# A change to a kernel

A Trainium2 kernel in raw Bass. Each change is traced through the code before it is run; then its result is given, and at the end why.

## The inputs

From the reference program:

~~~python
kernel_name = 'mk_gps_d2_gnn_r64_a6e6fc'
~~~

The reference program's inputs, by name, type and shape:

~~~text
x: float32 [1024, 512]
src: int32 [16384]
dst: int32 [16384]
edge_weight: float32 [16384]
L0_gnn_weight: float32 [512, 512]
L0_mix_ln1_g: float32 [2, 512]
L0_mix_ln1_b: float32 [2, 512]
L0_mix_ln2_g: float32 [2, 512]
L0_mix_ln2_b: float32 [2, 512]
L0_mix_Wq: float32 [2, 512, 512]
L0_mix_bq: float32 [2, 512]
L0_mix_Wk: float32 [2, 512, 512]
L0_mix_bk: float32 [2, 512]
L0_mix_Wv: float32 [2, 512, 512]
L0_mix_bv: float32 [2, 512]
L0_mix_Wo: float32 [2, 512, 512]
L0_mix_bo: float32 [2, 512]
L0_mix_proj: float32 [2, 256, 64]
L0_mix_W1: float32 [2, 512, 2048]
L0_mix_b1: float32 [2, 2048]
L0_mix_W2: float32 [2, 2048, 512]
L0_mix_b2: float32 [2, 512]
L0_ffn_wg: float32 [512, 8]
L0_ffn_bg: float32 [8]
L0_ffn_w1: float32 [8, 512, 1024]
L0_ffn_w3: float32 [8, 512, 1024]
L0_ffn_w2: float32 [8, 1024, 512]
L1_gnn_fc_w: float32 [512, 512]
L1_gnn_fc_b: float32 [512]
L1_gnn_w1_1: float32 [512, 512]
L1_gnn_w2_1: float32 [512, 512]
L1_gnn_b_1: float32 [512]
L1_gnn_w1_2: float32 [512, 512]
L1_gnn_w2_2: float32 [512, 512]
L1_gnn_b_2: float32 [512]
L1_mix_W_v: float32 [512, 512]
L1_mix_W_theta: float32 [512, 512]
L1_ffn_Wa: float32 [3, 160, 160]
L1_ffn_ba: float32 [3, 160]
L1_ffn_Ws: float32 [3, 160, 160]
L1_ffn_bs: float32 [3, 160]
~~~

## The kernel

This version passes the check below. Parts that the changes do not touch are left out, as marked.

~~~python
from contextlib import ExitStack
import math
import numpy as np
import concourse.bass as bass
from concourse import mybir
F32 = mybir.dt.float32
F32R = mybir.dt.float32r
I32 = mybir.dt.int32
U32 = mybir.dt.uint32
ALU = mybir.AluOpType
ACT = mybir.ActivationFunctionType
AX_X = mybir.AxisListType.X
P = 128
N = 1024
D = 512
NT = N // P
NK = D // P
HALF = 512
# ... lines 19 to 23 left out
VW = DH + 1
# ... lines 25 to 33 left out
KERNEL_EPS = 1e-4
NORMALIZER = DH ** -0.25
JITTER = 2.0 * 0.01
# ... lines 37 to 42 stand in the diff
BANKS = 8
def visit_tiles(v):
    return 1 if v % 2 else 2
# ... lines 46 to 61 left out
def job_plan():
    stages = [("xn_T", 8, "AD"), ("gnn_w_T", 4, "AD"), ("hg", 8, "A"), ("edge_T", 1, "D")]
# ... lines 64 to 74 left out
    for v in range(VISITS):
# ... lines 76 to 78 left out
            stages.append((f"hT{v - 1}", 2 * visit_tiles(v - 1), "AD"))
        stages.append((f"u0.{v}", n, "D"))
        if v:
            stages.append((f"down_e{v - 1}", visit_tiles(v - 1), "A"))
        stages.append((f"g1.{v}", n, "A"))
        if v + 1 < VISITS:
            stages.append((f"xT{v + 1}", visit_tiles(v + 1), "AD"))
# ... lines 86 to 97 stand in the diff
        for _ in range(count):
# ... lines 99 to 107 stand in the diff
def gps_network(nc, a, out):
    x_in = a["x"]
    def square(w, col=0):
        return w[:, col:col + D].rearrange("(k p) n -> p k n", p=P)
# ... lines 112 to 167 left out
    with ExitStack() as ctx:
        ctx.enter_context(nc.allow_non_contiguous_dma(reason="short parameter vectors laid out as columns"))
        def sem(name):
            return ctx.enter_context(nc.semaphore(name))
        top = [(nc.sbuf_base + 63) // 64 * 64]
        def region(nbytes):
            at = top[0]
            top[0] += (nbytes + 63) // 64 * 64
            assert top[0] <= nc.sbuf_usable_end, (top[0], nc.sbuf_usable_end)
            return at
        def place(name, shape, dtype=F32, at=None):
            size = 4
            for s in shape[1:]:
                size *= s
            return nc.alloc_sbuf_tensor_at(name, shape, dtype, offset=region(size) if at is None else at)
        X = place("X", [P, NT, D])
        at_a = region(2 * 4 * 4096)
        op_a = place("op_a", [P, 2, 4096], F32R, at_a)
        kd = place("kd", [P, 2, NT, NBF], F32, at_a)
        o_tok = place("o_tok", [P, NT, D], F32, at_a + 4 * 4096)
        at_b = region(2 * 4 * 4096)
        op_b = place("op_b", [P, 2, 4096], F32R, at_b)
        q_T = place("q_T", [P, NK, N], F32, at_b)
# ... lines 191 to 202 stand in the diff
        zero = place("zero", [P, 4096], F32, at_v)
        key_row = place("key_row", [P, EB, P], F32, at_v)
        w_row = place("w_row", [P, EB, P], F32, at_v + 2048)
        same = place("same", [P, EB, P], F32, at_v + 4096)
        picked = place("picked", [P, EB, P], F32, at_v + 6144)
        edge_int = place("edge_int", [P, 2, P], I32, at_v + 8192)
        edge_f = place("edge_f", [P, 5, P], F32, at_v + 10240)
        at_e = region(4 * 4 * 4 * P)
# ... lines 211 to 216 left out
        ident = place("ident", [P, P])
# ... lines 218 to 270 left out
        h_op = place("h_op", [P, 2, 2, EF], F32R, at_a + 4 * 4096)
        x_op = place("x_op", [P, 2, 2, 2, D], F32R, at_b)
        x_slot = place("x_slot", [P, 2, 2, D], F32, at_b + 4 * 4096)
        y_slot = place("y_slot", [P, 2, 2, D], F32, at_b + 4 * 6144)
        y_got = place("y_got", [P, 2 * NT, D], F32, at_b)
        w_g = place("w_g", [P, 2, BLK], F32R, at_g)
# ... lines 277 to 289 stand in the diff
        u = place("u", [P, 2, NT, 4], F32, at_v + 12928)
        cnt16 = place("cnt16", [P, 2, 16], F32, at_v + 13184)
        masks = place("masks", [P, 6, NT], F32, at_v + 13312)
        onehot = place("onehot", [P, 2, NT, 16], F32, at_v + 13568)
        PS = ctx.enter_context(nc.psum_tensor("PS", [P, BANKS, HALF], F32))
        job_full = sem("job_full")
        job_act = sem("job_act")
        job_done = sem("job_done")
# ... lines 298 to 307 left out
        nibble_loaded = sem("nibble_loaded")
# ... lines 309 to 344 left out
        y_stored = [sem("y_stored0"), sem("y_stored1")]
        gathered = [sem(f"gathered{t}") for t in range(NT)]
        copied = sem("copied")
# ... lines 348 to 353 stand in the diff
        ROWS = ["bv0", "bo0", "b20", "bv1", "bo1", "b21", "fc_b", "b_1", "b_2"]
        row_src = {"fc_b": a["L1_gnn_fc_b"], "b_1": a["L1_gnn_b_1"], "b_2": a["L1_gnn_b_2"]}
        for l in range(DEPTH):
# ... lines 357 to 368 left out
        def _(sp):
# ... lines 370 to 399 left out
            for r in range(first_l1):
                load(r)
                if r == store_at:
                    for t in range(NT):
                        sp.wait_ge(job_act, ACTS[JOB["hg"] + t])
# ... lines 405 to 442 left out
        def _(pe):
            def bank(n):
                return PS[:, n % BANKS, :]
            def open_job(n):
                if n >= BANKS and "D" in WHO[n - BANKS]:
                    pe.wait_ge(job_done, DONES[n - BANKS])
                elif n >= BANKS:
                    pe.wait_ge(job_act, ACTS[n - BANKS])
            def evacuated(stage, count):
                n = JOB[stage] + count - 1
                if "D" in WHO[n]:
                    pe.wait_ge(job_done, DONES[n])
                else:
                    pe.wait_ge(job_act, ACTS[n])
            def split_mm(ps, lhs_hi, lhs_lo, rhs_hi, rhs_lo, start, stop):
                pe.matmul(ps, lhs_hi, rhs_hi, start=start, stop=False)
                pe.matmul(ps, lhs_hi, rhs_lo, start=False, stop=False)
                return pe.matmul(ps, lhs_lo, rhs_hi, start=False, stop=stop)
# ... lines 461 to 739 left out
            weight_transpose("fc_T", "l1_fc")
            evacuated("fc_T", 4)
            for t in range(NT):
                token_job(JOB["h"] + t, op_a, slot_of["l1_fc"] % SLOTS, t)
            for c in range(2):
# ... lines 745 to 750 stand in the diff
                    w_wait(f"cnt{g}.{t // 2}")
                    table_job(JOB[f"agg{g}"] + t, op_b, slot_of[f"cnt{g}.{t // 2}"] % SLOTS, t % 2)
                for c in range(2):
                    evacuated(f"agg{g}", 8)
# ... lines 755 to 759 left out
                for t in range(NT):
                    n = JOB[f"rst{g}"] + t
                    open_job(n)
                    token_mms(n, op_b, slot_of[f"gw1.{g}"] % SLOTS, t, True, False)
                    token_mms(n, op_a, slot_of[f"gw2.{g}"] % SLOTS, t, False, True).then_inc(job_full, 1)
            pe.wait_ge(u_ready, 1)
            for j in range(4):
# ... lines 767 to 811 stand in the diff
                return PS[:, n % BANKS, :]
            def ask_row(name, after_job):
                if after_job is not None:
                    act.wait_ge(job_done, DONES[after_job])
                act.dma_start(rowv[:, row_at[name] % 3, :], row_src[name].partition_broadcast(P)).then_inc(row_loaded[row_at[name] % 3], 16)
            def split_hi(name):
                s = slot_of[name]
                if s >= SLOTS:
                    act.wait_ge(job_full, slot_last_job[slot_order[s - SLOTS]] + 1)
# ... lines 821 to 823 left out
                act.activation(W[:, s % SLOTS, 0, :], raw[:, raw_no[name] % 2, :], ACT.Copy).then_inc(hi_done, 1)
# ... lines 825 to 828 left out
            def hi_transposed(stage, op, scale=1.0, bias=0.0):
                for c in range(2):
                    for j in range(NK):
                        n = JOB[stage] + 4 * c + j
                        act.wait_ge(job_full, n + 1)
                        dst = op[:, 0, j * N + c * HALF:j * N + (c + 1) * HALF]
                        if scale is None:
                            act.activation(dst, bank(n), ACT.Identity, scale=bias[0][:, j:j + 1], bias=bias[1][:, j:j + 1])\
                               .then_inc(job_act, 1)
                        else:
                            act.activation(dst, bank(n), ACT.Copy).then_inc(job_act, 1)
            def hi_slot(stage, name):
                s = slot_of[name]
                if s >= SLOTS:
                    act.wait_ge(job_full, slot_last_job[slot_order[s - SLOTS]] + 1)
                for k in range(NK):
                    n = JOB[stage] + k
                    act.wait_ge(job_full, n + 1)
                    act.activation(W[:, s % SLOTS, 0, k * D:(k + 1) * D], bank(n), ACT.Copy).then_inc(job_act, 1)
# ... lines 848 to 864 left out
            for t in range(NT):
                n = JOB["hg"] + t
                act.wait_ge(job_full, n + 1)
                act.activation(G[:, t, :], bank(n), ACT.Copy).then_inc(job_act, 1)
            for c in range(2):
                ln_sqrt(3 + c, c)
            for l in range(DEPTH):
# ... lines 872 to 875 left out
                act.activation(proj[DH:P, 1, :], bank(n)[DH:P, 0:NBF], ACT.Copy, scale=NORMALIZER).then_inc(job_act, 1)
                split_hi(f"wk{l}")
                for i, (x, dst) in enumerate((("q", q_T), ("k", k_T))):
                    for j in range(8):
# ... lines 880 to 882 left out
                        act.activation(dst[:, m, c * HALF:(c + 1) * HALF], bank(n), ACT.Identity,
                                       bias=colv[:, l, 8 + 4 * i + m:9 + 4 * i + m]).then_inc(job_act, 1)
# ... lines 885 to 888 left out
                    act.activation(dexp[:, i, :, :].rearrange("p t h -> p (t h)"), bank(n)[:, 0:NT * HEADS], ACT.Exp,
                                   scale=-1.0).then_inc(job_act, 1)
# ... lines 891 to 893 left out
                act.activation(vsum[:, :, 0:DH], bank(n).rearrange("p (h d) -> p h d", h=HEADS), ACT.Copy).then_inc(job_act, 1)
                for hp in range(HEADS // 2):
                    s = f"{l}.{hp}"
                    for t in range(NT):
                        n = JOB["kd" + s] + t
                        act.wait_ge(job_full, n + 1)
                        act.activation(kd[:, :, t, :], bank(n).rearrange("p (h m) -> p h m", h=2), ACT.Copy).then_inc(job_act, 1)
                    def query_exp(t):
                        n = JOB["qd" + s] + t
                        act.wait_ge(job_done, DONES[n])
# ... lines 904 to 907 left out
                    for h in range(2):
                        act.activation(kd[:, h, :, :], kd[:, h, :, :], ACT.Exp, bias=nkmax[:, h:h + 1]).then_inc(kexp_done, 1)
# ... lines 910 to 913 left out
                    act.activation(csum[:, :, :].rearrange("p h d -> p (h d)"), bank(n)[:, 0:2 * VW], ACT.Copy).then_inc(job_act, 1)
# ... lines 915 to 919 left out
                for fb in range(MLP):
                    for j in range(8):
# ... lines 922 to 924 left out
                        act.activation(G[:, j, :], bank(n), ACT.Gelu, bias=colv[:, l, 24 + m:25 + m]).then_inc(job_act, 1)
# ... lines 926 to 940 left out
            for h in range(2):
                act.wait_ge(job_full, JOB["up1.3"] + 8)
                raw_wait(act, f"hg{h}")
                act.activation(op_a[:, 0, h * BLK:(h + 1) * BLK], raw[:, raw_no[f"hg{h}"] % 2, :], ACT.Copy).then_inc(hi_done, 1)
# ... lines 945 to 957 left out
            def released(b):
# ... lines 959 to 961 left out
                else:
                    stage = f"down_e{v}" if which == "w2" else f"{'g' if which == 'w1' else 'u'}{fb}.{v}"
                    act.wait_ge(job_full, JOB[stage] + visit_tiles(v))
            def block_to_hi(b):
# ... lines 966 to 974 left out
                act.activation(ring_w[b % RING][:, 0, :], ring_raw[b % RING], ACT.Copy).then_inc(block_hi, 1)
            def x_hi(v):
                for i in range(visit_tiles(v)):
                    n = JOB[f"xT{v}"] + i
                    act.wait_ge(job_full, n + 1)
                    act.activation(x_op[:, v % 2, i, 0, :], bank(n), ACT.Copy).then_inc(job_act, 1)
            def gelu_half(v, fb):
                for i in range(visit_tiles(v)):
                    n = JOB[f"g{fb}.{v}"] + i
                    act.wait_ge(job_full, n + 1)
                    act.activation(h_tok[:, v % 2, i, fb * D:(fb + 1) * D], bank(n), ACT.Gelu).then_inc(job_act, 1)
                block_to_hi(BLOCK_AT[v, "w1", fb] + RING)
            def h_hi(v):
                for i in range(visit_tiles(v)):
                    for j in range(FB):
                        n = JOB[f"hT{v}"] + FB * i + j
                        act.wait_ge(job_full, n + 1)
                        act.activation(h_op[:, i, 0, j * D:(j + 1) * D], bank(n), ACT.Copy).then_inc(job_act, 1)
            def y_out(v):
# ... lines 994 to 997 left out
                for i in range(k):
                    n = JOB[f"down_e{v}"] + i
                    act.wait_ge(job_full, n + 1)
                    act.activation(y_slot[:, v % 2, i, :], bank(n), ACT.Copy).then_inc(job_act, 1)
                block_to_hi(BLOCK_AT[v, "w2", 1] + RING)
                act.wait_ge(job_act, ACTS[JOB[f"down_e{v}"] + k - 1])
# ... lines 1004 to 1026 left out
            act.wait_ge(job_done, DONES[n])
            act.activation(norm[:, :], norm[:, :], ACT.Sqrt).then_inc(achain, 1)
            hi_slot("wv_T", "l1_wv")
            for t in range(NT):
                n = JOB["xwv"] + t
                act.wait_ge(job_full, n + 1)
                act.activation(xwv[:, t, :], bank(n), ACT.Copy).then_inc(job_act, 1)
            hi_slot("wth_T", "l1_wth")
            for t in range(NT):
                n = JOB["theta"] + t
                act.wait_ge(job_full, n + 1)
                act.activation(theta[:, t, :], bank(n), ACT.Copy).then_inc(job_act, 1)
            hi_slot("kv", "kv")
            n = JOB["mean"]
            act.wait_ge(job_full, n + 1)
            act.activation(mean_row[:, :], bank(n), ACT.Copy, scale=1.0 / N).then_inc(job_act, 1)
            hi_slot("fc_T", "l1_fc")
# ... lines 1044 to 1049 stand in the diff
                split_hi(f"cnt{g}.3")
                split_hi(f"gw1.{g}")
                split_hi(f"gw2.{g}")
                hi_transposed(f"f_T{g}", op_b)
                if g == 0:
                    split_hi("cnt1.0")
                    split_hi("cnt1.1")
                    split_hi("cnt1.2")
# ... lines 1058 to 1073 stand in the diff
                return PS[:, n % BANKS, :]
            count = [0]
            def link(ins, loop=0):
                count[0] += 1
                ins.then_inc(dchain, 1)
                dve.wait_ge(dchain, count[0] + loop)
            def layer_norm(i, c, dst):
                for q in range(4):
                    ins = dve.bn_stats(stats[:, q, :], X[:, 4 * c + q, :])
                link(ins)
                for q in range(4):
                    ins = dve.bn_aggr(mv[:, 4 * c + q, :], stats[:, q, :])
                ins.then_inc(var_ready, 1)
                dve.wait_ge(std_ready, i)
                link(dve.reciprocal(rstd[:, 4 * c:4 * c + 4], sd[:, 4 * c:4 * c + 4]))
                for q in range(4):
                    t = 4 * c + q
                    ins = dve.tensor_scalar(dst[:, t, :], X[:, t, :], mv[:, t, 0:1], rstd[:, t:t + 1], ALU.subtract, ALU.mult)
                ins.then_inc(ln_ready, 1)
            def lo_transposed(stage, op, gb=None):
                for c in range(2):
                    for j in range(NK):
                        n = JOB[stage] + 4 * c + j
                        at = slice(j * N + c * HALF, j * N + (c + 1) * HALF)
                        if gb is not None:
                            dve.wait_ge(job_act, ACTS[n])
                            link(dve.tensor_scalar(tmp[:, j % 2, :], bank(n), gb[0][:, j:j + 1], gb[1][:, j:j + 1], ALU.mult, ALU.add))
                            dve.tensor_tensor(op[:, 1, at], tmp[:, j % 2, :], op[:, 0, at].bitcast(F32), ALU.subtract).then_inc(job_done, 1)
                        else:
                            dve.wait_ge(job_act, ACTS[n])
                            dve.tensor_tensor(op[:, 1, at], bank(n), op[:, 0, at].bitcast(F32), ALU.subtract).then_inc(job_done, 1)
            def lo_slot(stage, name):
                s = slot_of[name] % SLOTS
                for k in range(NK):
                    n = JOB[stage] + k
                    at = slice(k * D, (k + 1) * D)
                    dve.wait_ge(job_act, ACTS[n])
                    dve.tensor_tensor(W[:, s, 1, at], bank(n), W[:, s, 0, at].bitcast(F32), ALU.subtract).then_inc(job_done, 1)
            def row_wait(name):
                dve.wait_ge(row_loaded[row_at[name] % 3], 16 * (row_at[name] // 3 + 1))
            def edge_batch(b):
# ... lines 1115 to 1124 left out
                for i in range(2):
                    ins = dve.scalar_tensor_tensor(out=batch[:, 2 + i, :], in0=keycols[:, i, cs], scalar=trash[:, :],
                                                   in1=batch[:, 1, :], op0=ALU.subtract, op1=ALU.mult)
                link(ins)
                for i in range(2):
                    ins = dve.tensor_scalar(edge_ix[:, i, cs], batch[:, 2 + i, :], trash[:, :], None, ALU.add)
                ins.then_inc(edge_ready, 1)
# ... lines 1132 to 1138 left out
            for i in range(2):
                ins = dve.tensor_copy(edge_f[:, i, :], edge_int[:, i, :])
            link(ins)
            for i in range(2):
                ins = dve.scalar_tensor_tensor(out=edge_f[:, 2 + i, :], in0=edge_f[:, 1 - i, :], scalar=float(N),
                                               in1=edge_f[:, i, :], op0=ALU.mult, op1=ALU.add)
            ins.then_inc(keys_ready, 1)
# ... lines 1146 to 1151 left out
            for l in range(DEPTH):
                lo_transposed(f"y_T{l}", op_a, (colv[:, l, 0:4], colv[:, l, 4:8]))
                for i, (x, src) in enumerate((("q", q_T), ("k", k_T))):
                    for j in range(8):
                        n = JOB[f"{x}{l}"] + j
                        at = src[:, j // 2, (j % 2) * HALF:(j % 2 + 1) * HALF]
                        dve.wait_ge(job_act, ACTS[n])
# ... lines 1159 to 1162 left out
                for t in range(NT):
                    n = JOB[f"v{l}"] + t
                    dve.wait_ge(job_full, n + 1)
                    if t == 0:
                        dve.wait_ge(job_act, ACTS[JOB[f"dk{l}"]])
# ... lines 1168 to 1171 left out
                for hp in range(HEADS // 2):
                    s = f"{l}.{hp}"
                    for t in range(NT):
                        n = JOB["kd" + s] + t
                        dve.wait_ge(job_act, ACTS[n])
                        dve.tensor_reduce(kmax[:, :, t], bank(n).rearrange("p (h m) -> p h m", h=2), AX_X, ALU.max)\
                            .then_inc(job_done, 1)
                    dve.wait_ge(job_done, DONES[JOB["kd" + s] + 7])
                    dve.tensor_reduce(kmaxp[:, 0, :], kmax[:, :, :], AX_X, ALU.max).then_inc(kmax_ready, 1)
                    for t in range(NT):
# ... lines 1182 to 1187 left out
                        dve.tensor_tensor(G[:, t, :].rearrange("p (h m) -> p h m", h=2), bank(n).rearrange("p (h m) -> p h m", h=2),
                                          nqmax[:, t, :].unsqueeze(2).to_broadcast([P, 2, NBF]), ALU.add).then_inc(job_done, 1)
# ... lines 1190 to 1196 left out
                    def normalise(t):
                        n = JOB[("o_a" if t < 4 else "o_b") + s] + t % 4
                        dve.wait_ge(job_full, n + 1)
                        for h in range(2):
                            ins = dve.scalar_tensor_tensor(out=num[:, t % 2, h, :], in0=bank(n)[:, h * VW:(h + 1) * VW],
# ... lines 1202 to 1211 left out
                    for h in range(2):
                        ins = dve.tensor_tensor(ctx_sb[:, 2 * h:2 * h + 2, :], bank(n)[:, 2 * h * VW:2 * (h + 1) * VW].rearrange("p (m d) -> p m d", m=2),
# ... lines 1214 to 1328 left out
            past, base = slot_all[:, 0, :, :], slot_all[:, 1, :, :]
# ... lines 1330 to 1372 left out
            def x_lo(v):
                for i in range(visit_tiles(v)):
                    n = JOB[f"xT{v}"] + i
                    dve.wait_ge(job_act, ACTS[n])
                    dve.tensor_tensor(x_op[:, v % 2, i, 1, :], bank(n), x_op[:, v % 2, i, 0, :].bitcast(F32), ALU.subtract)\
                       .then_inc(job_done, 1)
            def h_lo(v):
                for i in range(visit_tiles(v)):
                    for j in range(FB):
                        n = JOB[f"hT{v}"] + FB * i + j
                        at = slice(j * D, (j + 1) * D)
                        dve.wait_ge(job_act, ACTS[n])
                        dve.tensor_tensor(h_op[:, i, 1, at], bank(n), h_op[:, i, 0, at].bitcast(F32), ALU.subtract).then_inc(job_done, 1)
            def gated(v, fb):
                for i in range(visit_tiles(v)):
                    n = JOB[f"u{fb}.{v}"] + i
                    at = slice(fb * D, (fb + 1) * D)
                    dve.wait_ge(job_act, ACTS[JOB[f"g{fb}.{v}"] + i])
# ... lines 1391 to 1427 left out
            for t in range(NT):
                n = JOB["xkv"] + t
                dve.wait_ge(job_full, n + 1)
                if t == 0:
                    dve.wait_ge(job_act, ACTS[JOB["mean"]])
# ... lines 1433 to 1441 left out
            dve.wait_ge(job_done, DONES[JOB["h"] + 7])
            def scaled_by_norm():
                for t in range(NT):
                    at = slice(t * D, (t + 1) * D)
                    link(dve.tensor_scalar(op_b[:, 0, at], G[:, t, :], norm[:, t:t + 1], None, ALU.mult))
# ... lines 1447 to 1453 stand in the diff
                    n = JOB[f"agg{g}"] + t
                    dve.wait_ge(job_full, n + 1)
                    dve.tensor_scalar(G[:, t, :], bank(n), norm[:, t:t + 1], 0.9, ALU.mult, ALU.mult).then_inc(job_done, 1)
# ... lines 1457 to 1459 left out
                for t in range(NT):
# ... lines 1461 to 1468 left out
                    dve.wait_ge(job_done, DONES[n])
# ... lines 1470 to 1478 left out
            link(dve.tensor_scalar(nibv[:, 2, :, :], nibv[:, 0, :, :], 0.0, None, ALU.is_gt))
            for pos in range(2):
# ... lines 1481 to 1487 stand in the diff
            link(dve.tensor_tensor(masks[:, 3, :], masks[:, 0, :], masks[:, 1, :], ALU.mult))
            link(dve.tensor_tensor(masks[:, 4, :], masks[:, 0, :], masks[:, 3, :], ALU.subtract))
            link(dve.tensor_tensor(masks[:, 4, :], masks[:, 4, :], masks[:, 2, :], ALU.mult))
            link(dve.tensor_tensor(masks[:, 5, :], masks[:, 3, :], masks[:, 4, :], ALU.add))
# ... lines 1492 to 1511 stand in the diff
            link(dve.tensor_scalar(yf, yf, -ROUNDER, None, ALU.add))
            for p in range(2):
                y3 = yo[:, p, :, :, :].rearrange("p b t o -> p b (t o)")
                mk = masks[:, 3 + p, :].unsqueeze(2).to_broadcast([P, NT, 2])
                for pos in range(2):
                    ins = dve.tensor_tensor(yo[:, p, pos, :, :], yo[:, p, pos, :, :], mk, ALU.mult)
# ... lines 1518 to 1520 left out
            for pos in range(2):
                ins = dve.tensor_tensor(onehot[:, pos, :, :], cnt16[:, 1, :].unsqueeze(1).to_broadcast([P, NT, 16]),
                                        yo[:, 0, pos, :, 0].unsqueeze(2).to_broadcast([P, NT, 16]), ALU.is_equal)
            link(ins)
            for pos in range(2):
                ins = dve.tensor_tensor(onehot[:, pos, :, :], onehot[:, pos, :, :],
# ... lines 1527 to 1537 left out
        def _(pool):
            count = [0]
            def link(ins):
                count[0] += 1
                ins.then_inc(pchain, 1)
                pool.wait_ge(pchain, count[0])
            def lo(name):
# ... lines 1545 to 1552 left out
                pool.tensor_tensor(lo_at, raw[:, r % 2, :], hi_at.bitcast(F32), ALU.subtract).then_inc(lo_done, 1)
# ... lines 1554 to 1682 left out
            def gcn_scale(g, which):
# ... lines 1684 to 1690 left out
                link(pool.tensor_scalar(lower[:, :], ident[:, :], (1.0 - beta) * by, 1.0, ALU.mult, ALU.mult))
                for k in range(NK):
                    at = slice(k * D + k * P, k * D + (k + 1) * P)
                    ins = pool.tensor_tensor(raw[:, r % 2, at], raw[:, r % 2, at], lower[:, :], ALU.add)
# ... lines 1695 to 1710 stand in the diff
            for g in range(2):
                for q in range(4):
                    lo(f"cnt{g}.{q}")
                gcn_scale(g, 1)
# ... lines 1715 to 1722 stand in the diff
    from concourse import mybir as _mybir
    from concourse.bass_utils import run_bass_kernel_spmd as _run
    nc = _bacc.Bacc("TRN2", target_bir_lowering=False, num_devices=1)
# ... lines 1726 to 1734 left out
~~~

## The check

Each version is built for the chip and then run in the instruction-level simulator with its race detector on. The run must end, and the outputs must be finite and agree with the reference within bounds. A version can fail by a data race, a semaphore race, a deadlock, NaN or inf, wrong values, a read of memory that it has not written, or a refusal by the build. The simulator fills memory that was never written with NaN and refuses most reads of bytes that still belong to an earlier tile.

## Change 1, to the kernel above

~~~diff
--- before.py
+++ after.py
@@ -37,6 +37,8 @@
 GE = 160
 GE_LO = GE - P
 RESULT, OUT_LO, CARRY = 100, 128, 160
+STEPS = 4
+W1_COLS = 5 * P + 2 * P + 3 * 4
 ROUNDER = 1.5 * 2.0 ** 23
 BLK = 2048
 SLOTS = 3
@@ -86,12 +88,19 @@
         stages.append((f"u1.{v}", n, "D"))
     stages += [(f"hT{VISITS - 1}", 2 * visit_tiles(VISITS - 1), "AD"), (f"down_e{VISITS - 1}", visit_tiles(VISITS - 1), "A")]
     stages += [("x3_T", 8, "AD"), ("deg", 1, "D"), ("wv_T", 4, "AD"), ("xwv", 8, "A"), ("wth_T", 4, "AD"), ("theta", 8, "A"),
-               ("kv", 4, "AD"), ("mean", 1, "A"), ("xkv", 8, "D"), ("fc_T", 4, "AD"), ("h", 8, "D"), ("h_T", 8, "AD")]
+               ("kv", 4, "AD"), ("mean", 1, "A"), ("xkv", 8, "D"), ("fc_T", 4, "AD"), ("h", 8, "D"), ("h_T", 8, "AD"),
+               ("w0_T", 1, "A"), ("w1_T", 2, "AD")]
     for g in range(2):
         stages += [(f"agg{g}", 8, "D"), (f"f_T{g}", 8, "AD"), (f"rst{g}", 8, "D")]
-    stages += [("u_T", 4, "D"), ("w1_T", 2, "D")]
-    for i in range(8):
-        stages += [(f"alu{i}", 4, "A"), (f"alu_out{i}", 1, "D")]
+    stages.append(("u_T", 4, "D"))
+    for i in range(STEPS + 2):
+        if i < STEPS:
+            stages.append((f"alu_in{i}", 3, "A"))
+        if 0 < i <= STEPS:
+            stages.append((f"alu_mid{i - 1}", 3, "A"))
+        if i > 1:
+            stages.append((f"alu_out{i - 2}", 1, "D"))
+    stages.append(("alu_T", 1, "D"))
     first, who, acts, dones = {}, [], [], []
     for name, count, engines in stages:
         first[name] = len(who)
@@ -99,9 +108,10 @@
             who.append(engines)
             acts.append((acts[-1] if acts else 0) + ("A" in engines))
             dones.append((dones[-1] if dones else 0) + ("D" in engines))
-    first["alu"] = first["alu0"]
     return first, who, acts, dones
 JOB, WHO, ACTS, DONES = job_plan()
+SPLIT_ORDER = [(0, 0)] + [(layer, i + 1 - layer) for i in range(STEPS - 1) for layer in (0, 1)] + [(1, STEPS - 1)]
+SPLITS = {at: i + 1 for i, at in enumerate(SPLIT_ORDER)}
 class Block:
     def __init__(self, name, kind, source, last_job):
         self.name, self.kind, self.source, self.last_job = name, kind, source, last_job
@@ -191,12 +201,12 @@
         k_T = place("k_T", [P, NK, N], F32, at_b + 4 * 4096)
         xwv = place("xwv", [P, NT, D], F32, at_b)
         theta = place("theta", [P, NT, D], F32, at_b + 4 * 4096)
-        h1 = place("h1", [P, 4, HALF], F32, at_a)
-        h2 = place("h2", [P, 4, HALF], F32, at_a + 4 * 4 * HALF)
-        u_T = place("u_T", [4, 2, N], F32, at_b)
+        h_full = place("h_full", [P, 2, 2, 3, HALF], F32, at_a)
+        h_split = place("h_split", [P, 2, 2, 5, HALF], F32R, at_a + 4 * 12 * HALF)
         at_g = region(4 * NT * D)
         G = place("G", [P, NT, D], F32, at_g)
-        W = place("W", [P, SLOTS, 2, BLK], F32R)
+        at_w = region(4 * SLOTS * 2 * BLK)
+        W = place("W", [P, SLOTS, 2, BLK], F32R, at_w)
         raw = place("raw", [P, 2, BLK])
         at_v = region(4 * NT * HEADS * VW)
         V = place("V", [P, NT, HEADS, VW], F32, at_v)
@@ -277,13 +287,20 @@
         raw_e = place("raw_e", [P, BLK], F32, at_e)
         raw_v = place("raw_v", [P, BLK], F32, at_v + 8192)
         mean_row = place("mean_row", [P, D], F32, at_v)
-        w0_T = place("w0_T", [4, 2, GE], F32, at_v + 2048)
-        wn_a = place("wn_a", [P, 2, GE], F32, at_v + 4096)
-        wn_b = place("wn_b", [GE_LO, 2, GE], F32, at_v + 5632)
-        w1_T = place("w1_T", [P, 2, 2, GE], F32, at_v + 7168)
-        w2_T = place("w2_T", [P, 2, 2, 2], F32, at_v + 9792)
-        b_hid = place("b_hid", [P, 2, 2, 2], F32, at_v + 9856)
-        b_out = place("b_out", [P, 2, 2], F32, at_v + 9920)
+        w1_T = place("w1_T", [P, 2, W1_COLS], F32R, at_v + 2048)
+        w0_T = place("w0_T", [12, 3 * P], F32R, at_v + 8448)
+        w0_raw = place("w0_raw", [P, 3, 4], F32, at_v + 9984 - 48)
+        w1_a = place("w1_a", [P, 2, 2 * P], F32, at_e + 4096)
+        w1_r = place("w1_r", [P, 3 * P], F32, at_e + 6144)
+        w2_n = place("w2_n", [4, 3 * P], F32, at_e)
+        w0_hi = place("w0_hi", [P, 3, 4], F32R, at_e + 7680)
+        w0_n = place("w0_n", [P, 3, 12], F32, at_e + 7744)
+        b_hid = place("b_hid", [P, 2, 3], F32, at_e + 7936)
+        b_out = place("b_out", [P, 2, 2], F32, at_e + 7968)
+        u_T = place("u_T", [12, 2, N], F32R, at_w)
+        y_T = place("y_T", [2 * GE_LO, N], F32, at_w + 4 * 2 * BLK)
+        u_hi = place("u_hi", [P, 2, NT, 4], F32R, at_w + 2 * 4 * 2 * BLK)
+        u_st = place("u_st", [P, 2, NT, 12], F32, at_w + 2 * 4 * 2 * BLK + 256)
         yo = place("yo", [P, 2, 2, NT, 2], F32, at_v + 9984)
         nib = place("nib", [P, NT, 4, 16], F32, at_v + 10496)
         nibv = place("nibv", [P, 3, NT, 4], F32, at_v + 12544)
@@ -348,6 +365,10 @@
         xs_ready = sem("xs_ready")
         deg_read = sem("deg_read")
         u_ready = sem("u_ready")
+        nibble_zeroed = sem("nibble_zeroed")
+        w0_ready = sem("w0_ready")
+        h_split_dve = sem("h_split_dve")
+        h_split_pool = sem("h_split_pool")
         out_ready = sem("out_ready")
         out_stored = sem("out_stored")
         block = ctx.enter_context(nc.Block())
@@ -745,6 +766,23 @@
                 evacuated("h", 8)
                 for j in range(NK):
                     transpose_job(JOB["h_T"] + 4 * c + j, G, c, j)
+            pe.wait_ge(w0_ready, 1)
+            n = JOB["w0_T"]
+            open_job(n)
+            for m in range(3):
+                mm = pe.transpose(bank(n)[0:12, m * P:(m + 1) * P], w0_n[:, m, :], ident[:, :])
+            mm.then_inc(job_full, 1)
+            n = JOB["w1_T"]
+            open_job(n)
+            for q in range(4):
+                mm = pe.transpose(bank(n)[:, q * P:(q + 1) * P], w1_a[:, q // 2, (q % 2) * P:(q % 2 + 1) * P], ident[:, :])
+            mm.then_inc(job_full, 1)
+            open_job(n + 1)
+            for q in range(3):
+                pe.transpose(bank(n + 1)[:, q * P:(q + 1) * P], w1_r[:, q * P:(q + 1) * P], ident[:, :])
+            for q in range(3):
+                mm = pe.transpose(bank(n + 1)[:, 3 * P + 4 * q:3 * P + 4 * q + 4], w2_n[:, q * P:(q + 1) * P], ident[0:4, 0:4])
+            mm.then_inc(job_full, 1)
             for g in range(2):
                 pe.wait_ge(xs_ready, g + 1)
                 for t in range(NT):
@@ -767,45 +805,57 @@
                 n = JOB["u_T"] + j
                 open_job(n)
                 for q in range(4):
-                    mm = pe.transpose(bank(n)[0:4, q * P:(q + 1) * P], u[:, j // 2, 4 * (j % 2) + q, :], ident[:, :])
+                    mm = pe.transpose(bank(n)[0:12, q * P:(q + 1) * P], u_st[:, j // 2, 4 * (j % 2) + q, :], ident[:, :])
                 mm.then_inc(job_full, 1)
-            pe.wait_ge(nibble_loaded, 16 * PARAMS_NIBBLE)
-            for p in range(2):
-                n = JOB["w1_T"] + p
+            evacuated("u_T", 4)
+            def layer_job(n, m, layer, i):
+                hi = lambda s: h_split[:, layer, i % 2, s, :]
+                both = h_split[:, layer, i % 2, 4, :]
+                rest = h_split[0:2 * GE_LO, layer, i % 2, 4, :]
                 open_job(n)
-                pe.transpose(bank(n)[:, 0:P], wn_a[:, p, 0:P], ident[:, :])
-                pe.transpose(bank(n)[:, P:GE], wn_b[:, p, 0:P], ident[0:GE_LO, 0:GE_LO])
-                pe.transpose(bank(n)[0:GE_LO, GE:GE + P], wn_a[:, p, P:GE], ident[:, :])
-                pe.transpose(bank(n)[0:GE_LO, GE + P:2 * GE], wn_b[:, p, P:GE], ident[0:GE_LO, 0:GE_LO])\
-                    .then_inc(job_full, 1)
-            evacuated("w1_T", 2)
-            for i in range(8):
-                p, pos, c = i // 4, i // 2 % 2, i % 2
-                base = JOB["alu"] + 5 * i
-                b2 = 2 * (i % 2)
-                tok = slice(c * HALF, (c + 1) * HALF)
-                open_job(base)
-                pe.matmul(bank(base), w0_T[:, p, 0:P], u_T[:, pos, tok], start=True, stop=True).then_inc(job_full, 1)
-                open_job(base + 1)
-                pe.matmul(bank(base + 1)[0:GE_LO, :], w0_T[:, p, P:GE], u_T[:, pos, tok], start=True, stop=True)\
-                    .then_inc(job_full, 1)
-                pe.wait_ge(job_act, ACTS[base + 1])
-                for m, rows_m in ((0, slice(0, P)), (1, slice(P, GE))):
-                    n = base + 2 + m
-                    M = rows_m.stop - rows_m.start
+                for s in range(2):
+                    cols = s * 2 * P
+                    if m == s:
+                        at, r_at, M = slice(cols, cols + P), slice(cols + P, cols + 2 * P), P
+                    elif m == 2:
+                        at, r_at, M = slice(4 * P + s * P, 4 * P + (s + 1) * P), slice(6 * P, 7 * P), P
+                    elif m == 3:
+                        at, r_at, M = slice(7 * P + 4 * s, 7 * P + 4 * s + 4), slice(7 * P + 8, 7 * P + 12), 4
+                    else:
+                        continue
+                    split_mm(bank(n)[0:M, :], w1_T[:, 0, at], w1_T[:, 1, at], hi(2 * s), hi(2 * s + 1), s == 0 or m == s, False)
+                pe.matmul(bank(n)[0:M, :], w1_T[:, 0, r_at], both, start=False, stop=False)
+                pe.matmul(bank(n)[0:M, :], w1_T[0:2 * GE_LO, 1, r_at], rest, start=False, stop=True).then_inc(job_full, 1)
+            def alu_in(i):
+                for m in range(3):
+                    n = JOB[f"alu_in{i}"] + m
                     open_job(n)
-                    pe.matmul(bank(n)[0:M, :], w1_T[:, p, 0, rows_m], h1[:, b2, :], start=True, stop=False)
-                    pe.matmul(bank(n)[0:M, :], w1_T[0:GE_LO, p, 1, rows_m], h1[0:GE_LO, b2 + 1, :], start=False, stop=True)\
-                        .then_inc(job_full, 1)
-                pe.wait_ge(job_act, ACTS[base + 3])
-                n = base + 4
-                open_job(n)
-                for q in range(4):
-                    at = slice(q * P, (q + 1) * P)
-                    pe.matmul(bank(n)[:, 2 * q:2 * q + 2], h2[:, b2, at], w2_T[:, p, 0, :], start=True, stop=False)
-                    mm = pe.matmul(bank(n)[:, 2 * q:2 * q + 2], h2[0:GE_LO, b2 + 1, at], w2_T[0:GE_LO, p, 1, :],
-                                   start=False, stop=True)
-                mm.then_inc(job_full, 1)
+                    pe.matmul(bank(n), w0_T[:, m * P:(m + 1) * P], u_T[:, i // 2, (i % 2) * HALF:(i % 2 + 1) * HALF],
+                              start=True, stop=True).then_inc(job_full, 1)
+            def split_wait(layer, i):
+                pe.wait_ge(h_split_dve, SPLITS[layer, i])
+                pe.wait_ge(h_split_pool, SPLITS[layer, i])
+            def alu_mid(i):
+                split_wait(0, i)
+                for m in range(3):
+                    layer_job(JOB[f"alu_mid{i}"] + m, m, 0, i)
+            def alu_out(i):
+                split_wait(1, i)
+                layer_job(JOB[f"alu_out{i}"], 3, 1, i)
+            for i in range(STEPS + 2):
+                if i < STEPS:
+                    alu_in(i)
+                if 0 < i <= STEPS:
+                    alu_mid(i - 1)
+                if i > 1:
+                    alu_out(i - 2)
+            evacuated(f"alu_out{STEPS - 1}", 1)
+            n = JOB["alu_T"]
+            open_job(n)
+            for t in range(NT):
+                mm = pe.transpose(bank(n)[:, t * 2 * GE_LO:(t + 1) * 2 * GE_LO], y_T[:, t * P:(t + 1) * P],
+                                  ident[0:2 * GE_LO, 0:2 * GE_LO])
+            mm.then_inc(job_full, 1)
         @block.scalar
         def _(act):
             def bank(n):
@@ -1044,6 +1094,13 @@
             split_hi("cnt0.0")
             split_hi("cnt0.1")
             hi_transposed("h_T", op_a)
+            n = JOB["w0_T"]
+            act.wait_ge(job_full, n + 1)
+            act.activation(w0_T[:, :], bank(n)[0:12, 0:3 * P], ACT.Copy).then_inc(job_act, 1)
+            for i, (at, cols) in enumerate(((0, 4 * P), (4 * P, 3 * P + 12))):
+                n = JOB["w1_T"] + i
+                act.wait_ge(job_full, n + 1)
+                act.activation(w1_T[:, 0, at:at + cols], bank(n)[:, 0:cols], ACT.Copy).then_inc(job_act, 1)
             for g in range(2):
                 if g == 0:
                     split_hi("cnt0.2")
@@ -1058,16 +1115,16 @@
                 else:
                     ln_sqrt(LN1 + 4, 0)
                     ln_sqrt(LN1 + 5, 1)
-            for i in range(8):
-                p = i // 4
-                base = JOB["alu"] + 5 * i
-                b2 = 2 * (i % 2)
-                for layer, dst in ((0, h1), (1, h2)):
-                    for m, M in ((0, P), (1, GE_LO)):
-                        n = base + 2 * layer + m
-                        act.wait_ge(job_full, n + 1)
-                        act.activation(dst[0:M, b2 + m, :], bank(n)[0:M, :], ACT.Relu, bias=b_hid[0:M, p, layer, m:m + 1])\
-                            .then_inc(job_act, 1)
+            def relu(stage, i, layer):
+                for m in range(3):
+                    n = JOB[f"{stage}{i}"] + m
+                    act.wait_ge(job_full, n + 1)
+                    act.activation(h_full[:, layer, i % 2, m, :], bank(n), ACT.Relu, bias=b_hid[:, layer, m:m + 1]).then_inc(job_act, 1)
+            for i in range(STEPS + 1):
+                if i < STEPS:
+                    relu("alu_in", i, 0)
+                if i:
+                    relu("alu_mid", i - 1, 1)
         @block.vector
         def _(dve):
             def bank(n):
@@ -1447,7 +1504,17 @@
                     ins = dve.scalar_tensor_tensor(out=op_b[:, 1, at], in0=G[:, t, :], scalar=norm[:, t:t + 1],
                                                    in1=op_b[:, 0, at].bitcast(F32), op0=ALU.mult, op1=ALU.subtract)
                 ins.then_inc(xs_ready, 1)
+            dve.wait_ge(nibble_loaded, 16 * PARAMS_NIBBLE)
+            link(dve.tensor_copy(w0_hi[:, :, :], w0_raw[:, :, :]))
+            dve.tensor_copy(w0_n[:, :, 0:4], w0_hi[:, :, :].bitcast(F32))
+            dve.tensor_copy(w0_n[:, :, 4:8], w0_hi[:, :, :].bitcast(F32))
+            dve.tensor_tensor(w0_n[:, :, 8:12], w0_raw[:, :, :], w0_hi[:, :, :].bitcast(F32), ALU.subtract).then_inc(w0_ready, 1)
             lo_transposed("h_T", op_a)
+            for i, (at, cols) in enumerate(((0, 4 * P), (4 * P, 3 * P + 12))):
+                n = JOB["w1_T"] + i
+                dve.wait_ge(job_act, ACTS[n])
+                dve.tensor_tensor(w1_T[:, 1, at:at + cols], bank(n)[:, 0:cols], w1_T[:, 0, at:at + cols].bitcast(F32), ALU.subtract)\
+                   .then_inc(job_done, 1)
             for g in range(2):
                 scaled_by_norm()
                 for t in range(NT):
@@ -1481,7 +1548,14 @@
                 dve.tensor_tensor(u[:, pos, :, 0], nibv[:, 1, :, pos], nibv[:, 2, :, pos], ALU.mult)
                 dve.tensor_tensor(u[:, pos, :, 1], nibv[:, 1, :, 2 + pos], nibv[:, 2, :, 2 + pos], ALU.mult)
                 ins = dve.tensor_copy(u[:, pos, :, 2:4], G[:, :, 105:107])
+            link(ins)
+            link(dve.tensor_copy(u_hi[:, :, :, :], u[:, :, :, :]))
+            for pos in range(2):
+                dve.tensor_copy(u_st[:, pos, :, 0:4], u_hi[:, pos, :, :].bitcast(F32))
+                dve.tensor_tensor(u_st[:, pos, :, 4:8], u[:, pos, :, :], u_hi[:, pos, :, :].bitcast(F32), ALU.subtract)
+                ins = dve.tensor_copy(u_st[:, pos, :, 8:12], u_hi[:, pos, :, :].bitcast(F32))
             ins.then_inc(u_ready, 1)
+            dve.memset(y_T[:, :], 0.0)
             for i in range(3):
                 ins = dve.tensor_scalar(masks[:, i, :], G[:, :, i], 0.5, None, ALU.is_gt)
             link(ins)
@@ -1492,20 +1566,34 @@
             for j in range(4):
                 n = JOB["u_T"] + j
                 dve.wait_ge(job_full, n + 1)
-                dve.tensor_copy(u_T[:, j // 2, (j % 2) * HALF:(j % 2 + 1) * HALF], bank(n)[0:4, :]).then_inc(job_done, 1)
+                dve.tensor_copy(u_T[:, j // 2, (j % 2) * HALF:(j % 2 + 1) * HALF], bank(n)[0:12, :]).then_inc(job_done, 1)
+            def alu_split(layer, i):
+                n = JOB[f"alu_mid{i}" if layer else f"alu_in{i}"]
+                for s in range(2):
+                    dve.wait_ge(job_act, ACTS[n + s])
+                    full, hi, lo = h_full[:, layer, i % 2, s, :], h_split[:, layer, i % 2, 2 * s, :], h_split[:, layer, i % 2, 2 * s + 1, :]
+                    link(dve.tensor_copy(hi, full))
+                    ins = dve.tensor_tensor(lo, full, hi.bitcast(F32), ALU.subtract)
+                ins.then_inc(h_split_dve, 1)
+            for i in range(STEPS + 2):
+                if i < STEPS:
+                    alu_split(0, i)
+                if 0 < i <= STEPS:
+                    alu_split(1, i - 1)
+                if i > 1:
+                    n = JOB[f"alu_out{i - 2}"]
+                    pos, c = (i - 2) // 2, (i - 2) % 2
+                    dve.wait_ge(job_full, n + 1)
+                    dve.tensor_copy(y_T[GE_LO * pos:GE_LO * pos + 4, c * HALF:(c + 1) * HALF], bank(n)[0:4, :]).then_inc(job_done, 1)
+            n = JOB["alu_T"]
+            dve.wait_ge(job_full, n + 1)
             for p in range(2):
-                n = JOB["w1_T"] + p
-                dve.wait_ge(job_full, n + 1)
-                dve.tensor_copy(w1_T[:, p, 0, :], bank(n)[:, 0:GE])
-                dve.tensor_copy(w1_T[0:GE_LO, p, 1, :], bank(n)[0:GE_LO, GE:2 * GE]).then_inc(job_done, 1)
-            for i in range(8):
-                p, pos, c = i // 4, i // 2 % 2, i % 2
-                base = JOB["alu"] + 5 * i
-                n = base + 4
-                dve.wait_ge(job_full, n + 1)
-                dve.tensor_tensor(yo[:, p, pos, 4 * c:4 * c + 4, :], bank(n)[:, 0:8].rearrange("p (t o) -> p t o", o=2),
-                                  b_out[:, p, :].unsqueeze(1).to_broadcast([P, 4, 2]), ALU.add).then_inc(job_done, 1)
-            dve.wait_ge(job_done, DONES[JOB["alu"] + 39])
+                for pos in range(2):
+                    at = GE_LO * pos + 2 * p
+                    ins = dve.tensor_tensor(yo[:, p, pos, :, :], bank(n).rearrange("p (t r) -> p t r", t=NT)[:, :, at:at + 2],
+                                            b_out[:, p, :].unsqueeze(1).to_broadcast([P, NT, 2]), ALU.add)
+            ins.then_inc(job_done, 1)
+            dve.wait_ge(job_done, DONES[n])
             yf = yo[:, :, :, :, :].rearrange("p a b t o -> p (a b t o)")
             link(dve.tensor_scalar(yf, yf, 0.0, 15.0, ALU.max, ALU.min))
             link(dve.tensor_scalar(yf, yf, ROUNDER, None, ALU.add))
@@ -1695,16 +1783,32 @@
                 ins.then_inc(scaled, 1)
             lo_wait(pool, len(STREAM) - 3)
             lo_wait(pool, len(STREAM) - 2)
+            for tile in (w1_a, w1_r, w2_n):
+                ins = pool.memset(tile[(slice(None),) * len(tile.shape)], 0.0)
+            link(ins)
             for p, (w, b) in enumerate((("L1_ffn_Wa", "L1_ffn_ba"), ("L1_ffn_Ws", "L1_ffn_bs"))):
+                at = p * GE_LO
                 with nc.allow_non_contiguous_dma(reason="a few hundred numbers"):
                     for i, col in enumerate((0, 35)):
-                        pool.dma_start(w0_T[2 * i:2 * i + 2, p, :], a[w][0, :, col:col + 2].rearrange("o c -> c o")).then_inc(nibble_loaded, 16)
-                    pool.dma_start(wn_a[:, p, :], a[w][1, 0:P, :]).then_inc(nibble_loaded, 16)
-                    pool.dma_start(wn_b[:, p, :], a[w][1, P:GE, :]).then_inc(nibble_loaded, 16)
-                    for k, (i0, i1) in enumerate(((0, P), (P, GE))):
-                        pool.dma_start(w2_T[0:i1 - i0, p, k, :], a[w][2, RESULT:RESULT + 2, i0:i1].rearrange("o i -> i o")).then_inc(nibble_loaded, 16)
+                        pool.dma_start(w0_raw[:, p, 2 * i:2 * i + 2], a[w][0, 0:P, col:col + 2]).then_inc(nibble_loaded, 16)
+                        for twice in (0, 2 * GE_LO):
+                            pool.dma_start(w0_raw[twice + at:twice + at + GE_LO, 2, 2 * i:2 * i + 2], a[w][0, P:GE, col:col + 2])\
+                                .then_inc(nibble_loaded, 16)
+                    pool.dma_start(w1_a[:, p, 0:P], a[w][1, 0:P, 0:P]).then_inc(nibble_loaded, 16)
+                    pool.dma_start(w2_n[2 * p:2 * p + 2, p * P:(p + 1) * P], a[w][2, RESULT:RESULT + 2, 0:P]).then_inc(nibble_loaded, 16)
+                    for twice in (0, 2 * GE_LO):
+                        rest = slice(twice + at, twice + at + GE_LO)
+                        pool.dma_start(w1_a[:, p, P + twice + at:P + twice + at + GE_LO], a[w][1, 0:P, P:GE]).then_inc(nibble_loaded, 16)
+                        pool.dma_start(w1_r[rest, p * P:(p + 1) * P], a[w][1, P:GE, 0:P]).then_inc(nibble_loaded, 16)
+                        for again in (0, 2 * GE_LO):
+                            pool.dma_start(w1_r[rest, 2 * P + again + at:2 * P + again + at + GE_LO], a[w][1, P:GE, P:GE])\
+                                .then_inc(nibble_loaded, 16)
+                        pool.dma_start(w2_n[2 * p:2 * p + 2, 2 * P + twice + at:2 * P + twice + at + GE_LO],
+                                       a[w][2, RESULT:RESULT + 2, P:GE]).then_inc(nibble_loaded, 16)
                         for layer in range(2):
-                            pool.dma_start(b_hid[0:i1 - i0, p, layer, k:k + 1], a[b][layer, i0:i1].rearrange("(i o) -> i o", o=1)).then_inc(nibble_loaded, 16)
+                            pool.dma_start(b_hid[rest, layer, 2:3], a[b][layer, P:GE].rearrange("(i o) -> i o", o=1)).then_inc(nibble_loaded, 16)
+                    for layer in range(2):
+                        pool.dma_start(b_hid[:, layer, p:p + 1], a[b][layer, 0:P].rearrange("(i o) -> i o", o=1)).then_inc(nibble_loaded, 16)
                     pool.dma_start(b_out[:, p, :], a[b][2, RESULT:RESULT + 2].partition_broadcast(P)).then_inc(nibble_loaded, 16)
             pool.iota(cnt16[:, 0, :], [[-1, 16]], base=16, channel_multiplier=0, allow_small_or_imprecise_dtypes=True)
             link(pool.iota(cnt16[:, 1, :], [[1, 16]], base=0, channel_multiplier=0, allow_small_or_imprecise_dtypes=True))
@@ -1715,8 +1819,17 @@
                 lo(f"gw1.{g}")
                 gcn_scale(g, 2)
                 lo(f"gw2.{g}")
+            def rest_split(layer, i):
+                n = JOB[f"alu_mid{i}" if layer else f"alu_in{i}"] + 2
+                full, both = h_full[:, layer, i % 2, 2, :], h_split[:, layer, i % 2, 4, :]
+                low = slice(2 * GE_LO, P)
+                pool.wait_ge(job_act, ACTS[n])
+                link(pool.tensor_copy(both, full))
+                pool.tensor_tensor(both[low, :], full[low, :], both[low, :].bitcast(F32), ALU.subtract).then_inc(h_split_pool, 1)
+            for layer, i in SPLIT_ORDER:
+                rest_split(layer, i)
 PARAMS_MIX = 7 * DEPTH + 2
-PARAMS_NIBBLE = 2 * 11
+PARAMS_NIBBLE = 2 * 25
 def kernel(**inputs):
     import numpy as _np
     import concourse.bacc as _bacc
~~~

### Trace

1. The hunks in order.
- Constants: STEPS = 4 and W1_COLS = 640 + 256 + 12 = 908.
- Job plan: w0_T (1, A) is added and w1_T (2, AD) moves before agg; u_T (4, D); alu_in, alu_mid and alu_out are pipelined; alu_T is added; SPLIT_ORDER is new.
- Placement: h_full and h_split in at_a/at_b; u_T, y_T, u_hi and u_st over W; w1_T, w0_T and w0_raw in at_v; small staging tiles in at_e.
- Semaphores: nibble_zeroed, w0_ready, h_split_dve, h_split_pool.
- PE: weight transposes, 12-row u_T, layer_job, alu_T.
- ACT: w0_T and w1_T hi copies, the relu pipeline.
- DVE: w0_n, w1_T lo, u_st, splits, y_T.
- Pool: memsets, 50 nibble DMAs, rest_split.

2. Nibble DMA count. Per p: w0_raw takes 2*(1 + 2) = 6, w1_a 1, w2_n 1; each of two `twice` trips has 1 + 1 + 2 + 1 + 2 = 7, so 14; b_hid 2, b_out 1. The total is 25, which matches `PARAMS_NIBBLE = 2 * 25`. DVE waits for all of it; `w0_ready` carries that to PE. nibble_zeroed is never waited on, so it is harmless.

3. Are the staged tiles fully written? w0_raw columns 0 and 1 get 128 partitions each; column 2 gets partitions 0, 32, 64 and 96 by 32s. w1_a, w1_r and w2_n are zeroed, with `link(ins)` before the DMAs. b_hid column 2 is covered the same way.

4. Sizes in at_e (4*4*4*128 = 8192 bytes). w2_n 0–1536; w1_a 4096–6144; w1_r 6144–7680; w0_hi 7680–7728; w0_n 7744–7888; b_hid 7936–7960; b_out 7968–7984. Nothing overlaps. Other tenants of at_e in the left-out lines are not judged.

5. Sizes at at_a. h_full is 2*2*3*512*4 = 24576 bytes; h_split starts there and is 40960 bytes, ending at 65536. at_a and at_b are 32768 each and adjacent, so the end is exact. They overlay op_a and op_b, last read by rst1 on PE; ACT first writes after a job_full of alu_in0, which is later on PE, and matmuls complete in program order.

6. Sizes over W. One slot is 2*2048*4 = 16384 bytes. u_T is 8192 in slot 0, y_T 4096 in slot 1, and u_hi (256) and u_st (768) in slot 2. PE's last read of W is rst1, whose results feed the G columns that u is built from. That closes the reuse.

7. Sizes in at_v. Do w1_T and w0_T fit side by side? `w1_T = place("w1_T", [P, 2, W1_COLS], F32R, at_v + 2048)` takes 2*908*4 = 7264 bytes, so 2048 to 9312. `w0_T = place("w0_T", [12, 3 * P], F32R, at_v + 8448)` takes 1536 bytes, 8448 to 9984. They overlap for 864 bytes, 8448–9312, on partitions 0–11. `place` with `at` given makes no space check.

8. Which elements? The second half of w1_T starts at 2048 + 3632 = 5680. Byte 8448 is (8448 - 5680)/4 = column 692 of w1_T[:, 1, :]. So w1_T[:, 1, 692:908] shares bytes with w0_T[:, 0:216].

9. Are both written, and in what order? ACT writes `w0_T[:, :]` from the w0_T job, then both hi halves of w1_T[:, 0, :], which end at 5680 and are clear of it. DVE then runs two trips: columns 0:512, then `at = 4 * P` with 396 columns, i.e. 512:908, into w1_T[:, 1]. The second trip waits on `ACTS[n]` of w1_T + 1, which is above the ACT count of w0_T. The overwrite is therefore ordered, with no race, and always lands after w0_T.

10. Who reads it afterwards? `pe.matmul(bank(n), w0_T[:, m * P:(m + 1) * P], ...)` in alu_in, for every i from 0 to 3. Nothing printed rewrites w0_T between. For m = 0, all 128 columns hold second-layer residuals (fp32 minus its F32R copy) on the 12 contraction partitions; for m = 1, columns 128–215 do, the first 88 of that tile. m = 2 reads 256–383 and is intact. PE reaches these after `evacuated("u_T", 4)`, whose job_done value is above that of w1_T, so this read is ordered too. The first-layer weights of the first network are mostly replaced by small finite numbers.

11. Does w0_raw (9936–9984), under w0_T's tail, matter? DVE's last read of it raises w0_ready, before the transpose that ACT waits on. That order is closed.

12. Pipeline reuse. PE runs in0; in1, mid0; in2, mid1, out0; in3, mid2, out1; mid3, out2; out3. h_split[0, slot 0] is rewritten after ACT has alu_in2, which follows mid0 on PE. h_full slot 0 likewise, since mid0 waited on both split semaphores. For layer 1, mid2 follows out0. Banks: job 8 of the run (mid0, m = 2) waits for ACT's job 0; out0 is job 15 and waits for job 7, mid0's second. ACT order in0, in1, mid0, in2, mid1 supplies these, so no cycle appears. DVE's split order (0,0), (0,1), (1,0), (0,2)… equals SPLIT_ORDER.

13. Group flags: m = 1 starts at s = 1 by `m == s`; m = 2 starts at s = 0 and accumulates at s = 1. Each tile is one bank of 512 columns, as the Trainium skill's PSUM page limits a matmul. alu_T fills 8*64 = 512 columns of one bank.

14. y_T memset precedes the row copies on DVE, with linked instructions between; every row PE transposes is written. No NaN source is seen.

15. Weighing: the one certain fault is the 864-byte overlay. It is ordered on every schedule, so the race detector has no reason to object, and the values stay finite. The first network's hidden layer, and so yo[:, 0], should come out wrong; the outputs are then clamped, rounded and masked, which could hide it. The forecast is wrong values.

Verdict before the run: it gives wrong values (chance of passing: 6 in 100).

### Result

The version was refused by the build.

~~~text
AssertionError: SBUF tensor w0_raw_142 offset=190288 not aligned to 32
  line 1845, in kernel: gps_network(nc, aps, out)
  line 292, in gps_network: w0_raw = place("w0_raw", [P, 3, 4], F32, at_v + 9984 - 48)
  line 192, in place: return nc.alloc_sbuf_tensor_at(name, shape, dtype, offset=region(size) if at is None else at)
~~~

## Trying a fix

The build refuses the placement of `w0_raw` because offset 190288 is not a multiple of 32: 190288 = 5946 * 32 + 16. `at_v` starts on a 64-byte boundary from `region`, and 9984 is a multiple of 32, so the change's `- 48` leaves 16 bytes over. The tile's size was used as its distance from `yo`; 64 keeps the 48 bytes below `yo` and aligned. The refusal also hides steps 7 to 10 of the trace: `w1_T` ends at 9312, but `w0_T` starts at 8448, so residuals replace first-layer weights. A repair must supply an aligned place for `w0_raw` and 1536 separate bytes for `w0_T`. The bytes of `mean_row` suit: `xkv` is the likely last reader of `mean_row`, and ACT writes `w0_T` only after `evacuated("h", 8)` on PE.

~~~diff
--- before.py
+++ after.py
@@ -289,6 +289,6 @@
         mean_row = place("mean_row", [P, D], F32, at_v)
         w1_T = place("w1_T", [P, 2, W1_COLS], F32R, at_v + 2048)
-        w0_T = place("w0_T", [12, 3 * P], F32R, at_v + 8448)
-        w0_raw = place("w0_raw", [P, 3, 4], F32, at_v + 9984 - 48)
+        w0_T = place("w0_T", [12, 3 * P], F32R, at_v)
+        w0_raw = place("w0_raw", [P, 3, 4], F32, at_v + 9984 - 64)
         w1_a = place("w1_a", [P, 2, 2 * P], F32, at_e + 4096)
         w1_r = place("w1_r", [P, 3 * P], F32, at_e + 6144)
~~~

`w0_raw` takes 9920 to 9968, aligned and clear of `w1_T`, which ends at 9312, and of `yo` at 9984. `w0_T` takes 0 to 1536, below `w1_T` at 2048, so both layers keep their weights. The other new offsets are multiples of 32. The new risk is a left-out reader of `mean_row` after `xkv`, or a left-out tenant of `at_e` that the staging tiles overwrite. Both seem less likely than a pass. Chance of passing: 74 in 100.

The patched version failed with a data race.

~~~text
RaceCondition: Serialization hazard (Pool instruction with Q7 core 0 reading SBUF partitions 64-79 then Pool instruction with Q7 core 4 reading SBUF partitions 64-79): the earlier instruction is Pool instruction #590 and engine Pool is only synchronized with Pool instructions through #589 when the current instruction issues; two Q7 cores both reading, or both writing, the same 16 SBUF partitions at the same time can corrupt data and hang the Pool engine (seen on trn2 hardware). Make the Pool engine wait for the earlier instruction's completion before it issues the current one.
Earlier instruction:
I-16789 :  PL TensorTensor wait:S[pchain]>=16 out=[dt.float32r@h_split_59_set+657408:[[10240, 64], [1, 512]]] in=[dt.float32@h_full_58_set+394240:[[6144, 64], [1, 512]], dt.float32@h_split_59_set+657408:[[10240, 64], [1, 512]]] op=AluOpType.subtract  update:S[h_split_pool]++1
Current instruction:
[cut]
~~~

### A second try, on top of the first

The first try's fault is gone: the kernel now builds, and a second fault that the refusal hid shows. Pool instruction #590 is the subtract in `rest_split` over `low`, partitions 64 to 127; its offsets are those of layer 0, slot 0. Cores are counted from an operand's start partition, so core 0 serves 64-79 there. The current instruction is cut from the message; by the code the next one is the next call's `tensor_copy(both, full)`, over all 128 partitions, where core 4 serves 64-79. `link` waits on the copy, #589, but the subtract raises only `h_split_pool`, on which Pool never waits. Pool must wait for each subtract before the next copy. The end of `rest_split`, which sets the fault off, covers every pair; `SPLITS` already holds the count.

~~~diff
--- before.py
+++ after.py
@@ -1827,4 +1827,5 @@
                 link(pool.tensor_copy(both, full))
                 pool.tensor_tensor(both[low, :], full[low, :], both[low, :].bitcast(F32), ALU.subtract).then_inc(h_split_pool, 1)
+                pool.wait_ge(h_split_pool, SPLITS[layer, i])
             for layer, i in SPLIT_ORDER:
                 rest_split(layer, i)
~~~

`rest_split` runs in `SPLIT_ORDER`, so after each call `h_split_pool` stands at `SPLITS[layer, i]`, and the wait is met by the subtract just issued. It cannot deadlock, since that subtract depends on nothing later. Each copy now starts after the previous subtract has finished on all cores, and the copy and subtract of one call were already linked. What remains is a fault later in the pipeline or wrong values that this race hid. Chance of passing: 80 in 100.

The patched version passed the check.

The patched version passed the check, though it was not run on a chip. The moves of `w0_raw` and `w0_T` answer the refusal and the overlay, but neither was run alone. The wait cures the Pool hazard and gives up the overlap of one call's subtract with the next call's copy. Naming `xkv` as last reader of `mean_row`, and taking `at_e` as free for the staging tiles, guessed at left-out lines; the pass is the only evidence for both.

## Why change 1 failed

The alignment rule comes from the message; it is stricter than the element-size rule for operands on the Trainium skill's page on SBUF. Earlier, each printed offset in this area kept to 32. The second fault's rule, against two Q7 cores both reading or both writing the same 16 partitions, also comes from its message. The Trainium skill's GPSIMD page gives the ground for it: consecutive Pool instructions are no barrier between Q7 cores. The printed lines before the change had no Pool operand starting at partition 64 to shift the cores.

On a chip. The build refuses this version, so no program exists and nothing reaches a chip.

The trace in hindsight. Step 7 stopped short. It noted that `place` with `at` given "makes no space check" and went no further into `nc.alloc_sbuf_tensor_at`. Step 11 then looked at `w0_raw` at 9936 only for lifetime. Neither reduced 9936 modulo 32.

The printed code hints at the rule without stating it: `region` rounds to 64, and the other explicit offsets shown, such as 9984, 10496, 12544, 12928 and the new 7744 and 7968, are all multiples of 32.

The overlay of steps 7 to 9 holds. Step 10 is wrong in one detail: the last 12 of the overwritten columns, `w0_T[:, 204:216]`, lie over `w1_T[:, 1, 896:908]`, which holds residuals of the output layer, not of the second. Steps 10 and 15 also name only the first network as damaged, although `w0_T[:, 128:216]` belongs to the second network, so `yo[:, 1]` was at risk too. The overlay was never run, because the build stopped earlier. The patched version lacks it: `w0_T` at `at_v` ends at 1536, before `w1_T` begins.

Step 12 followed the slots and banks but not the Q7 cores, so it missed that `low` starts at partition 64 while the next copy starts at partition 0. Step 15 failed twice: it called the overlay "the one certain fault" and forecast wrong values without checking what the build would accept, and behind the refusal stood a Pool hazard to which the race detector did object.

To carry over. When a change places SBUF tensors at hand-computed offsets, reduce each offset modulo the allocator's alignment (32 in this message) before tracing overlaps. An offset formed by subtracting a tile's size from a region's end deserves this check first. Where two Pool compute instructions with no wait between them have operands that start at different partitions, count the Q7 cores from each start. If different cores both read, or both write, the same 16 partitions, or one reads what the other wrote, Pool must wait for the earlier instruction.
